# A change to a kernel

A Trainium2 kernel in raw Bass. Each change is traced through the code before it is run; then its result is given, and at the end why.

## The inputs

The reference program's inputs, by name, type and shape:

~~~text
x: float32 [3125, 256]
src: int32 [50000]
dst: int32 [50000]
edge_attr_2: float32 [50000, 2]
L0_gnn_W1: float32 [256, 128]
L0_gnn_b1: float32 [128]
L0_gnn_W2: float32 [128, 256]
L0_gnn_b2: float32 [256]
L1_gnn_W_forward: float32 [64, 256]
L1_gnn_W_reverse: float32 [64, 256]
L1_gnn_attn_forward: float32 [1, 4, 64]
L2_gnn_W0: float32 [256, 256]
L2_gnn_al0: float32 [4, 64]
L2_gnn_ar0: float32 [4, 64]
L2_gnn_W1: float32 [256, 256]
L2_gnn_al1: float32 [4, 64]
L2_gnn_ar1: float32 [4, 64]
L2_gnn_W2: float32 [256, 256]
L2_gnn_al2: float32 [4, 64]
L2_gnn_ar2: float32 [4, 64]
L3_gnn_W: float32 [256, 256]
L3_gnn_att_src: float32 [4, 64]
L3_gnn_att_dst: float32 [4, 64]
L3_gnn_bias: float32 [256]
~~~

## The kernel

This version passes the check below. Parts that the changes do not touch are left out, as marked.

~~~python
from contextlib import ExitStack
import concourse.bass as bass
from concourse import mybir
from concourse.alu_op_type import AluOpType as ALU
ACT = mybir.ActivationFunctionType
AX = mybir.AxisListType
F32 = mybir.dt.float32
F16 = mybir.dt.float16
BF16 = mybir.dt.bfloat16
I32 = mybir.dt.int32
U32 = mybir.dt.uint32
RMAX = bass.bass_isa.ReduceOp.max
P = 128
N = 3125
E = 50000
NB = -(-N // P)
NP = NB * P
T = 392
GT = 14
G = T // GT
SLOTS = 4
RING = GT // 2
TC = T // 4
# ... lines 24 to 27 left out
H = 4
D = 64
DW = D + 1
# ... lines 31 to 34 left out
    def __init__(self, sem, n=0):
        self.sem, self.n = sem, n
    def add(self, ins, by=1):
# ... lines 38 to 45 left out
class Scope:
    def __init__(self, nc, ctx, tag):
        self.nc, self.ctx, self.tag, self.sems = nc, ctx, tag, []
        ctx.callback(self.release)
    def release(self):
        nums = sorted(x.num for x in self.sems)
        while nums:
            k = 1
            while k < len(nums) and nums[k] == nums[0] + k:
                k += 1
            self.nc.gpsimd.sem_clear(range(nums[0], nums[0] + k))
            nums = nums[k:]
        for x in self.sems:
            self.nc.release_semaphore(x)
    def sb(self, name, shape, dt):
        return self.ctx.enter_context(self.nc.sbuf_tensor(f"{self.tag}_{name}", shape, dt))
    def ps(self, name, shape, dt=F32):
        return self.ctx.enter_context(self.nc.psum_tensor(f"{self.tag}_{name}", shape, dt))
    def sem(self, name):
        self.sems.append(self.nc.alloc_semaphore(f"{self.tag}_{name}"))
        return self.sems[-1]
    def pool_dma_sem(self, name):
        return self.nc.alloc_semaphore(f"{self.tag}_{name}")
def flat(ap):
    return ap.rearrange("p a f -> p (a f)")
def spread(ap, n, width):
    return ap.rearrange("p (n o) -> p n o", o=1).to_broadcast([P, n, width])
def rows_of(ap):
    return ap.rearrange("(b p) f -> p b f", p=P)
LG = 16
NLG = 26
TILES = LG * NLG
class Records:
    def __init__(self, nc, ctx):
        self.dram = nc.dram_tensor("records", (P * TILES, 4), F32).ap()
        self.rec = ctx.enter_context(nc.sbuf_tensor("rec", [P, T, 4], F32))
        self.place = ctx.enter_context(nc.sbuf_tensor("place", [P, T], U32))
        self.tile_block = ctx.enter_context(nc.sbuf_tensor("tile_block", [P, TILES], I32))
# ... lines 84 to 91 left out
def load_nodes(nc, x, x_in, w, w_in, ident):
    with ExitStack() as ctx:
        s = Scope(nc, ctx, "load")
        zeroed, x_loaded, ident_set = s.sem("zeroed"), s.sem("x_loaded"), s.sem("ident_set")
        block = ctx.enter_context(nc.Block())
        @block.vector
        def _(dve):
            dve.memset(x[:, NB - 1, :], 0.0).then_inc(zeroed, 1)
        @block.sync
        def _(sync):
            full = (NB - 1) * P
            sync.dma_start(x[:, 0:NB - 1, :], rows_of(x_in[0:full, :])).then_inc(x_loaded, 16)
            sync.wait_ge(zeroed, 1)
            sync.dma_start(x[0:N - full, NB - 1, :], x_in[full:N, :]).then_inc(x_loaded, 16)
            sync.dma_start(w[:], w_in.rearrange("(k p) n -> p k n", p=P)).then_inc(x_loaded, 16)
            sync.wait_ge(x_loaded, 48)
        @block.gpsimd
        def _(pool):
            pool.memset(ident[:], 0.0).then_inc(ident_set, 1)
            pool.wait_ge(ident_set, 1)
            pool.affine_select(out=ident[:], in_=ident[:], compare_op=ALU.not_equal, fill=1.0, base=0,
                               pattern=[[-1, P]], channel_multiplier=1).then_inc(ident_set, 1)
            pool.wait_ge(ident_set, 2)
NG = 5
BG = NB // NG
def normalise(nc, tag, x, h, records=None):
    with ExitStack() as ctx:
# ... lines 119 to 127 left out
        block = ctx.enter_context(nc.Block())
# ... lines 129 to 131 left out
        def _(pool):
            if records is not None:
                scatter_records(pool, records, 12)
        @block.vector
        def _(dve):
            dve.memset(eps[:], 1e-5).then_inc(eps_set, 1)
            for g in range(NG + 1):
                if g < NG:
                    for b in range(g * BG, (g + 1) * BG):
                        dve.bn_stats(stats[:, b, :], x[:, b, :]).then_inc(stats_ready, 1)
                    dve.wait_ge(stats_ready, (g + 1) * BG)
                    for b in range(g * BG, (g + 1) * BG):
                        dve.bn_aggr(mv[:, b, :], stats[:, b, :]).then_inc(mv_ready, 1)
                if g >= 1:
                    at = group(g - 1)
                    dve.wait_ge(sd_ready, g)
                    dve.reciprocal(rstd[:, at], sd[:, at]).then_inc(rstd_ready, 1)
                    dve.wait_ge(rstd_ready, g)
                    dve.scalar_tensor_tensor(shift[:, at], mv[:, at, 0], -1.0, rstd[:, at], ALU.mult, ALU.mult).then_inc(shift_ready, 1)
        @block.scalar
        def _(act):
            act.wait_ge(eps_set, 1)
            for g in range(NG + 1):
                if g < NG:
                    act.wait_ge(mv_ready, (g + 1) * BG)
                    act.activation(sd[:, group(g)], mv[:, group(g), 1], ACT.Sqrt, bias=eps[:, 0:1]).then_inc(sd_ready, 1)
                if g >= 1:
                    act.wait_ge(shift_ready, g)
                    for b in range((g - 1) * BG, g * BG):
                        act.activation(h[:, b, :], x[:, b, :], ACT.Relu, bias=shift[:, b:b + 1],
# ... lines 162 to 170 stand in the diff
        raw = s.sb("raw", [P, kk * P], F32) if stacked else None
        vectors = s.sb("vectors", [P, 2, H * D], F32) if full > width else None
        products = s.sb("products", [P, 2, kk, H * D], F32) if full > width else None
        turned = s.sb("turned", [P, UN, kk * P], F32)
        bias_all = s.sb("bias_all", [P, 1, 256], F32) if biased else None
        bias_in, bias_added = s.sem("bias_in"), s.sem("bias_added")
        ps_t = s.ps("ps_t", [P, UN, 512])
        ps_o = s.ps("ps_o", [P, UN, 512])
        w_in, w_ready, w_turned, w_multiplied = s.sem("w_in"), s.sem("w_ready"), s.sem("w_turned"), s.sem("w_multiplied")
        turn_ready, turn_copied, made, taken = (s.sem(n) for n in (
            "turn_ready", "turn_copied", "made", "taken"))
        block = ctx.enter_context(nc.Block())
        @block.sync
        def _(sync):
            if biased:
                sync.dma_start(bias_all[:, 0, :], biased[1].rearrange("(a n) -> a n", a=1).to_broadcast([P, 256])).then_inc(bias_in, 16)
            if stacked:
                sync.dma_start(raw[0:64, :], stacked[0]).then_inc(w_in, 16)
                sync.dma_start(raw[64:P, :], stacked[1]).then_inc(w_in, 16)
# ... lines 190 to 198 stand in the diff
                pool.wait_ge(bias_in, 16)
                for g in range(NG):
                    rows = biased[0][:, g * BG:(g + 1) * BG, :]
                    pool.tensor_tensor(rows, rows, bias_all[:].to_broadcast([P, BG, 256]), ALU.add).then_inc(bias_added, 1)
                pool.wait_ge(bias_added, NG)
            if records is not None:
                scatter_records(pool, records, 4 if biased else 16)
        @block.tensor
        def _(pe):
            if stacked:
                pe.wait_ge(w_in, 48)
                for k in range(kk):
                    last = pe.transpose(ps_o[:, 0, k * P:(k + 1) * P], raw[:, k * P:(k + 1) * P], ident[:])
                last.then_inc(w_turned, 1)
            for n in range(NB + 2):
                if n < NB:
                    if n >= UN:
                        pe.wait_ge(turn_copied, n - UN + 1)
                    for k in range(kk):
                        last = pe.transpose(ps_t[:, n % UN, k * P:(k + 1) * P], h[:, n, k * P:(k + 1) * P], ident[:])
                    last.then_inc(turn_ready, 1)
# ... lines 220 to 234 stand in the diff
                    last.then_inc(made, 1)
        @block.scalar
        def _(act):
            for n in range(NB):
                act.wait_ge(turn_ready, n + 1)
                if n >= UN:
                    act.wait_ge(made, n - UN + 1)
                act.copy(turned[:, n % UN, :], ps_t[:, n % UN, 0:kk * P]).then_inc(turn_copied, 1)
        @block.vector
        def _(dve):
            if stacked:
                dve.wait_ge(w_turned, 1)
                dve.tensor_copy(w[:, :, 0:width], ps_o[:, 0, 0:kk * P].rearrange("p (k n) -> p k n", k=kk)).then_inc(w_ready, 1)
                dve.wait_ge(w_ready, 1)
                by_head = [P, kk, H, D]
                for k in range(2):
                    dve.tensor_tensor(products[:, k].rearrange("p c (h d) -> p c h d", h=H),
# ... lines 252 to 262 stand in the diff
                    dve.tensor_reduce(w[:, :, width + k * H:width + (k + 1) * H], products[:, k].rearrange("p c (h d) -> p c h d", h=H),
# ... lines 264 to 278 stand in the diff
        zeros_set = s.sem("zeros_set")
        block = ctx.enter_context(nc.Block())
        @block.vector
        def _(dve):
            dve.memset(zeros[:].bitcast(U32), 0).then_inc(zeros_set, 1)
        @block.scalar
        def _(act):
            act.wait_ge(zeros_set, 1)
            for q in range(ZD):
                act.dma_start(table.rearrange("(q p w) -> q p w", q=ZD, p=P)[q], zeros[:, 0:ZW]).then_inc(table_zero, 16)
def adjacency(nc, src, dst, attr, table, table_zero, zeros, room, key_rows, ident, dinv, records):
    with ExitStack() as ctx:
        s = Scope(nc, ctx, "adj")
        src_i = s.sb("src_i", [P, T], I32)
# ... lines 293 to 296 left out
        spare = s.sb("spare", [P, T], F32)
        after = s.sb("after", [P, P], BF16)
        pair = s.sb("pair", [P, 4], BF16)
        rows = s.sb("rows", [P, SLOTS, GT * P], F32)
        same = s.sb("same", [P, RING * (GT + 2), P], BF16)
        own = s.sb("own", [P, 2, RING, P], BF16)
# ... lines 303 to 312 left out
        nothing = s.sb("nothing", [P, P], BF16)
# ... lines 314 to 317 left out
        ps_t = s.ps("ps_t", [P, 4, P])
        ps_deg = s.ps("ps_deg", [P, 512])
        ps = s.ps("ps", [P, SLOTS, 512])
        at = s.sb("at", [P, T, 2], F32)
# ... lines 322 to 332 left out
        before = s.sb("before", [P, NB], F32)
# ... lines 334 to 339 left out
        attr_in, empty_set, empty_out, step_s, held_ready, held_summed, ends_ready, ends_turned, beyond_ready, beyond_summed, ranked = (
# ... lines 341 to 352 left out
        block = ctx.enter_context(nc.Block())
        @block.sync
        def _(sync):
            sync.dma_start(src_i[:], src).then_inc(edges_in, 16)
            sync.dma_start(dst_i[:], dst).then_inc(edges_in, 16)
            sync.dma_start(at[:], attr.rearrange("p (t c) -> p t c", c=2)).then_inc(attr_in, 16)
# ... lines 359 to 364 left out
            with sync.Fori(0, CELL_TURNS) as i:
                for u in range(SLOTS):
                    sync.wait_ge(row_free, i * SLOTS + u + 1)
                    sync.sem_inc(sp_pass, 1)
                    sync.dma_start(rows[:, u, :], key_rows[bass.ds((i * SLOTS + u) * GT, GT), :]
                                   .rearrange("(a t) p -> a (t p)", a=1).to_broadcast([P, GT * P])).then_inc(row_in[u], 16)
# ... lines 371 to 405 left out
        def _(pe):
# ... lines 407 to 409 left out
            for c in range(4):
                last = pe.transpose(ps_t[0:TC, c, :], key[:, c * TC:(c + 1) * TC], ident[:])
            last.then_inc(keys_turned, 1)
# ... lines 413 to 415 left out
            def rank_sums():
# ... lines 417 to 420 left out
                pe.transpose(ps_r[0:NB, 0, 0:P], records.ends[:], ident[:]).then_inc(ends_turned, 1)
# ... lines 422 to 424 left out
            def turn(i):
                for u in range(SLOTS):
# ... lines 427 to 429 left out
                    for half in range(2):
                        for r in range(RING):
# ... lines 432 to 434 left out
                            for k in range(j, GT):
                                last = pe.matmul(ps[:, u, 2 * k:2 * k + 2], same[:, r * GT + k, :], equal,
                                                 start=(j == 0 and k == 0), stop=False, skip_group_check=True)
                            if r < RING - 1:
                                last.then_inc(same_used, 1)
                        last.then_inc(same_used, 1)
# ... lines 441 to 446 left out
                    last.then_inc(counted, 1)
# ... lines 448 to 610 left out
TURN = CS * CBLK
# ... lines 612 to 617 left out
        ps = s.ps("ps", [P, TURN, 512])
# ... lines 619 to 622 left out
        block = ctx.enter_context(nc.Block())
        tab = table.rearrange("(b p) d -> p b d", p=P)
        @block.gpsimd
        def _(pool):
            scatter_records(pool, records, 88)
        @block.sync
        def _(sync):
            with sync.Fori(0, TURNS) as i:
                for u in range(CS):
                    sync.wait_ge(chunk_free, i * CS + u + 1)
                    sync.sem_inc(sp_pass, 1)
                    sync.dma_start(cols[:, u], tab[:, :, bass.ds((i * CS + u) * CW, CW)]).then_inc(chunk_in[u], 16)
            sync.wait_ge(chunk_free, TURNS * CS + 1)
            sync.dma_start(cols[:, 0, :, 0:P], tab[:, :, TURNS * TURN * P:NB * P]).then_inc(chunk_in[0], 16)
# ... lines 637 to 658 left out
        def _(dve):
            dve.sem_inc(bank_free, TURN)
            step = Count(dve_step)
            with dve.Fori(0, TURNS) as i:
                step.enter(i, TURN * per)
                for bank in range(TURN):
                    dve.wait_ge(summed, i * TURN + bank + 1)
                    emit(dve, bass.ds(i * TURN + bank, 1), ps[:, bank, :], step, tensors)
                    dve.sem_inc(bank_free, 1)
                step.leave(TURNS)
            dve.wait_ge(summed, NB)
            emit(dve, slice(NB - 1, NB), ps[:, 0, :], step, tensors)
# ... lines 671 to 673 left out
        rest = s.sb("rest", [P, NB, width], F32)
        step, hi_done, mid_done = s.sem("step"), s.sem("hi_done"), s.sem("mid_done")
        block = ctx.enter_context(nc.Block())
        groups = [slice(g * BG, (g + 1) * BG) for g in range(NG)]
        @block.gpsimd
        def _(pool):
            scatter_records(pool, records, 8)
        @block.vector
        def _(dve):
            for b in groups:
                dve.tensor_tensor(scaled[:, b, :], feats[:, b, :], spread(dinv[:, b], BG, width), ALU.mult).then_inc(step, 1)
            for g, b in enumerate(groups):
                dve.wait_ge(hi_done, g + 1)
                dve.tensor_tensor(rest[:, b, :], scaled[:, b, :], parts[:, b, 0:width], ALU.subtract).then_inc(step, 1)
            for g, b in enumerate(groups):
                dve.wait_ge(mid_done, g + 1)
                dve.tensor_tensor(parts[:, b, 2 * width:], rest[:, b, :], parts[:, b, width:2 * width], ALU.subtract).then_inc(step, 1)
            dve.wait_ge(step, 3 * NG)
        @block.scalar
        def _(act):
            for g, b in enumerate(groups):
                act.wait_ge(step, g + 1)
                act.copy(parts[:, b, 0:width], scaled[:, b, :]).then_inc(hi_done, 1)
            for g, b in enumerate(groups):
                act.wait_ge(step, NG + g + 1)
                act.copy(parts[:, b, width:2 * width], rest[:, b, :]).then_inc(mid_done, 1)
# ... lines 700 to 702 left out
        scaled = s.sb("scaled", [P, NB, width], F32)
        parts = s.sb("parts", [P, NB, 3 * width], BF16)
        next_parts = s.sb("next_parts", [P, NB, 3 * width], BF16)
        bias_all = s.sb("bias_all", [P, width], F32)
        bias_in = s.sem("bias_in")
# ... lines 708 to 710 left out
            def _(sync):
                sync.dma_start(bias_all[:], bias.rearrange("(a n) -> a n", a=1).to_broadcast([P, width])).then_inc(bias_in, 16)
                sync.wait_ge(bias_in, 16)
# ... lines 714 to 742 left out
BANKS = 6
# ... lines 744 to 751 left out
        block = ctx.enter_context(nc.Block())
        @block.sync
        def _(sync):
            sync.dma_start(rows_of(node_rows), rows[:]).then_inc(written, 16)
            sync.wait_ge(written, 16)
        @block.gpsimd
        def _(pool):
            scatter_records(pool, records, 4)
def edge_layer(nc, records, node_rows, ident, x):
    with ExitStack() as ctx:
# ... lines 762 to 792 left out
        ps = s.ps("ps", [P, BANKS, 512])
# ... lines 794 to 799 left out
        block = ctx.enter_context(nc.Block())
        @block.sync
        def _(sync):
            sync.wait_ge(records.scattered, T * 16)
            sync.dma_start(rec[:], records.dram.rearrange("(p j) c -> p j c", p=P)).then_inc(rec_in, 16)
        @block.gpsimd
        def _(pool):
            pool.iota(number_i[:], pattern=[[1, P]], base=0, channel_multiplier=0).then_inc(number_set, 1)
            scatter_records(pool, records, T)
            pool.wait_ge(rec_in, 16)
            for g in range(NLG):
                u = g % ROWS_RING
                if g >= ROWS_RING:
                    pool.wait_ge(row_free, g - ROWS_RING + 1)
                for k in range(LG):
                    j = g * LG + k
                    pool.indirect_dma_start(out=row[:, u, k, :], out_offset=None, in_=node_rows,
                                            in_offset=bass.IndirectOffsetOnAxis(rec[:, j, 0:1].bitcast(U32), 0),
                                            bounds_check=NP - 1).then_inc(gathered[u], 16)
# ... lines 819 to 885 left out
        def _(dve):
# ... lines 887 to 892 left out
            def own():
# ... lines 894 to 901 left out
            dve.tensor_scalar(away_from[:], rec[:, :, 1], -1.0, None, ALU.mult).then_inc(hot_const, 1)
# ... lines 903 to 922 left out
            def scores(g):
# ... lines 924 to 932 left out
                if g >= 1:
                    dve.wait_ge(turned, g)
                dve.tensor_reduce(top[:], score[:, v].rearrange("p k h -> p h k"), AX.X, ALU.max).then_inc(top_ready, 1)
            def best_so_far(g):
                dve.wait_ge(turned, g + 1)
                link(dve.tensor_reduce(new[:, g % 2:g % 2 + 1], ps_m[0:H, 0, 0:P], AX.X, ALU.max))
                link(dve.tensor_tensor(best[:, g + 1:g + 2], new[:, g % 2:g % 2 + 1], best[:, g:g + 1], ALU.max))
                dve.tensor_scalar(diag[:, g % 2, :], ident[0:H, 0:H], best[:, g + 1:g + 2], None, ALU.mult).then_inc(diag_ready, 1)
            def relative(g):
# ... lines 942 to 946 left out
                dve.tensor_tensor(low[:, v], score[:, v], m_all[:, g:g + 1, :].to_broadcast([P, LG, H]), ALU.subtract).then_inc(low_ready, 1)
                if g >= 1:
                    dve.tensor_tensor(fall[:, g, :], m_all[:, g - 1, :], m_all[:, g, :], ALU.subtract).then_inc(grow_ready, 1)
            def products(g):
# ... lines 951 to 953 left out
                items = [P, 2, H, D]
                for k in (slice(k, k + 2) for k in range(0, LG, 2)):
                    dve.tensor_tensor(heads[:, k, :, 0:D], msg[:, v, k, :].rearrange("p k (o d) -> p k o d", o=1).to_broadcast(items),
                                      heads[:, k, :, D:DW].to_broadcast(items), ALU.mult).then_inc(value_ready, 1)
            def blocks_of(g):
                _, at = nc.values_load_multi_w_load_instructions(records.tile_block[0:1, g * LG:(g + 1) * LG],
                                                                 engines=(mybir.EngineType.DVE,), min_val=0, max_val=NB - 1)
                return at
            def add(g, k, at):
# ... lines 963 to 970 left out
                dve.tensor_tensor(place, place, ps[:, j % BANKS, 0:MW], ALU.add).then_inc(bank_free, 1)
                dve.wait_ge(bank_free, j + 1)
            for g in range(NLG):
                at = blocks_of(g - 1) if g >= 1 else None
# ... lines 975 to 989 left out
            at = blocks_of(NLG - 1)
# ... lines 991 to 1015 left out
            for g in range(NG):
                b = slice(BG * g, BG * (g + 1))
                do(dve.tensor_tensor(x[:, b, :].rearrange("p b (h d) -> p b h d", h=H), x[:, b, :].rearrange("p b (h d) -> p b h d", h=H),
                                     heads[:, b, :, 0:D], ALU.add))
            own()
def attention_messages(nc, a, x, h, ident, records):
    node_rows = nc.dram_tensor("node_rows", (NP, F1), F32).ap()
    normalise(nc, "n1", x, h, records)
    with ExitStack() as ctx:
        rows = ctx.enter_context(nc.sbuf_tensor("l1_rows", [P, NB, F1], F32))
        project(nc, "pl", h, 2, None, 2 * D, rows, ident, (a["L1_gnn_W_forward"], a["L1_gnn_W_reverse"]),
                shared=a["L1_gnn_attn_forward"], records=records)
        source_rows(nc, rows, node_rows, records)
    edge_layer(nc, records, node_rows, ident, x)
HW = 3 * DW
WIDTHS = [4] * 4 + [3] * 3
WIDE = 4
CHUNKS = len(WIDTHS)
FIRST = [sum(WIDTHS[:i]) for i in range(CHUNKS + 1)]
GB = max(WIDTHS)
GC = GB * P
ITEMS = CHUNKS * H
SIZES = [4] * 4 + [3] * 3
UB = max(SIZES)
NU = len(SIZES)
UNITS = [(sum(SIZES[:q]), SIZES[q]) for q in range(NU)]
MASKS = 4
GROUPS = [(0, 8), (8, 16), (16, NB)]
LAST_UNIT = [1, 3, 6]
REACH = 80.0
TINY = 1e-37
# ... lines 1047 to 1055 stand in the diff
        cen = s.sb("cen", [P, NB, H], F32)
        z = s.sb("z", [P, NB, H], F32)
# ... lines 1058 to 1091 stand in the diff
            def do(ins):
                step.add(ins)
# ... lines 1094 to 1106 stand in the diff
            link(dve.scalar_tensor_tensor(mid[:], ext_all[:, 0:4], -REACH, mid[:], ALU.add, ALU.max))
            mid_all = mid[:].rearrange("p (o h) -> p o h", o=1).to_broadcast([P, NB, H])
            do(dve.tensor_tensor(cen[:], el, mid_all, ALU.subtract))
            assert step.n == CEN
            link(dve.tensor_tensor(z[:], er, mid_all, ALU.add))
            link(dve.tensor_scalar(z2[:], z[:], 0.2, None, ALU.mult))
            link(dve.tensor_tensor(top[:], z[:], z2[:], ALU.max))
            do(dve.tensor_tensor(z[:], z[:], top[:], ALU.subtract))
# ... lines 1115 to 1161 stand in the diff
                if 1 <= n <= 10:
                    rest_of(n - 1)
# ... lines 1164 to 1181 stand in the diff
        self.er = s.sb("er", [P, 2, GC], F32)
        self.col_in = [s.sem(f"col_in{g}") for g in range(len(GROUPS))]
        self.er_in = [s.sem(f"er_in{k}") for k in range(2)]
        self.tab = table.rearrange("(b p) d -> p b d", p=P)
        self.er_v = er_rows.rearrange("(b h) p -> h b p", h=H)
    def load_cols(self, sync, g, i):
        lo, hi = GROUPS[g]
        sync.dma_start(self.cols[:, lo:hi, 0:WIDTHS[i] * P], self.tab[:, lo:hi, FIRST[i] * P:FIRST[i + 1] * P]).then_inc(self.col_in[g], 16)
    def load_er(self, sync, n):
        i, k = divmod(n, H)
        sync.dma_start(self.er[:, n % 2, 0:WIDTHS[i] * P].rearrange("p (b q) -> p b q", b=WIDTHS[i]),
                       self.er_v[k:k + 1, FIRST[i]:FIRST[i + 1], :].to_broadcast([P, WIDTHS[i], P])).then_inc(self.er_in[n % 2], 16)
def attend(nc, tag, columns, t, parts, h, ident, residual, loops=None, last_x=None):
    with ExitStack() as ctx:
        s = Scope(nc, ctx, tag)
        cols, er, col_in, er_in = columns.cols, columns.er, columns.col_in, columns.er_in
        side = s.sb("side", [P, MASKS, UB, GC], F16)
        pos = s.sb("pos", [P, MASKS, UB, GC], F16)
        taken = s.sb("taken", [P, 2, GB, 2 * HW], F32)
        total = s.sb("total", [P, GB, DW], F32)
        bound = s.sb("bound", [P, GB], F32)
        rden = s.sb("rden", [P, GB], F32)
        eye = s.sb("eye", [P, P], F16) if loops is not None else None
        ps = s.ps("ps", [P, 2 * GB, 512])
        side_ready, pos_ready, masks_ready, masks_free, evacuated, taken_free, looped, finished, step_s, pe_pass = (
            s.sem(n) for n in ("side_ready", "pos_ready", "masks_ready", "masks_free", "evacuated", "taken_free", "looped",
                               "finished", "step", "pe_pass"))
        block = ctx.enter_context(nc.Block())
        @block.sync
        def _(sync):
            for n in range(ITEMS):
                i, k = divmod(n, H)
                if k == H - 1 and i + 1 < CHUNKS:
                    for g, (lo, hi) in enumerate(GROUPS):
                        sync.wait_ge(masks_ready, n * NU + LAST_UNIT[g] + 1)
                        columns.load_cols(sync, g, i + 1)
                if n + 2 < ITEMS:
                    sync.wait_ge(side_ready, (n + 1) * NU)
                    columns.load_er(sync, n + 2)
        @block.tensor
        def _(pe):
            pe.sem_inc(masks_free, MASKS)
            def item(n, k, nblk):
                pe.wait_ge(evacuated, n + 1)
                pe.sem_inc(pe_pass, 1)
                for q, (b0, nb) in enumerate(UNITS):
# ... lines 1228 to 1230 left out
                    for b in range(b0, b0 + nb):
                        for j in range(nblk):
# ... lines 1233 to 1235 left out
                            last = pe.matmul(bank[:, HW:2 * HW], side[:, slot, b - b0, j * P:(j + 1) * P], parts[:, b, 1, k, :],
                                             start=False, stop=(b == NB - 1), skip_group_check=True)
                    last.then_inc(masks_free, 1)
# ... lines 1239 to 1245 left out
        def _(act):
            def evacuate(n):
# ... lines 1248 to 1250 left out
                act.copy(taken[:, n % 2, 0:nblk, :], ps[:, GB * (n % 2):GB * (n % 2) + nblk, 0:2 * HW]).then_inc(evacuated, 1)
            act.sem_inc(evacuated, 2)
            for n in range(ITEMS):
                k, width = n % H, WIDTHS[n // H] * P
                act.wait_ge(er_in[n % 2], (n // 2 + 1) * 16)
                for q, (b0, nb) in enumerate(UNITS):
                    slot = (n * NU + q) % MASKS
                    act.wait_ge(masks_free, n * NU + q + 1)
                    for b in range(b0, b0 + nb):
                        last = act.activation(side[:, slot, b - b0, 0:width], er[:, n % 2, 0:width], ACT.Sigmoid,
                                              bias=t["elb"][:, b, k:k + 1], scale=STEEP)
                    last.then_inc(side_ready, 1)
# ... lines 1263 to 1266 left out
        def _(dve):
            step = Count(step_s)
            own = Count(looped)
# ... lines 1270 to 1283 left out
            def scale(n):
                rows, at, k, nblk = places(n)
                dve.wait_ge(step.sem, step.n)
                step.add(dve.tensor_tensor(third(n, 0), third(n, 0), spread(t["vs"][:, k, rows, :].rearrange("p b s -> p (b s)"), 2 * nblk, DW), ALU.mult))
            def both(n):
                rows, at, k, nblk = places(n)
# ... lines 1290 to 1292 left out
            def invert(n):
                rows, at, k, nblk = places(n)
# ... lines 1295 to 1298 left out
            def divide(n):
                rows, at, k, nblk = places(n)
# ... lines 1301 to 1304 left out
            def add(n):
                rows, at, k, nblk = places(n)
# ... lines 1307 to 1311 left out
            def positive(n, q):
# ... lines 1313 to 1315 left out
                if k == 0:
# ... lines 1317 to 1319 left out
                    if loops is not None:
# ... lines 1321 to 1323 left out
                        dve.wait_ge(own.sem, own.n)
                dve.wait_ge(side_ready, n * NU + q + 1)
                dve.tensor_tensor(pos[:, slot, 0:nb, 0:width], cols[:, b0:b0 + nb, 0:width], side[:, slot, 0:nb, 0:width], ALU.mult).then_inc(pos_ready, 1)
            def negative(n, q):
# ... lines 1328 to 1330 left out
                dve.tensor_tensor(side[:, slot, 0:nb, 0:width], cols[:, b0:b0 + nb, 0:width], pos[:, slot, 0:nb, 0:width],
                                  ALU.subtract).then_inc(masks_ready, 1)
            dve.sem_inc(taken_free, 2)
            if loops is not None:
                own.add(dve.tensor_copy(eye[:], ident[:]))
                dve.wait_ge(own.sem, own.n)
# ... lines 1337 to 1347 left out
            for part in (both, invert, divide, add):
                part(ITEMS - 2)
            for part in (add_middle, add_low, scale, both, invert, divide, add):
                part(ITEMS - 1)
            dve.wait_ge(step.sem, step.n)
            if loops is None:
                if last_x is not None:
                    dve.scalar_tensor_tensor(last_x[:], h[:], 0.0, last_x[:], ALU.max, ALU.add).then_inc(finished, 1)
                else:
                    dve.tensor_scalar(h[:], h[:], 0.0, None, ALU.max).then_inc(finished, 1)
                dve.wait_ge(finished, 1)
def gat_layer(nc, tag, table, er_rows, h, ident, weights, att_src, att_dst, residual, x=None, bias=None, last_x=None):
    with ExitStack() as ctx:
        s = Scope(nc, ctx, tag)
        t = {k: s.sb(k, [P, NB, H], F32) for k in ("elb", "u", "u2")}
        t["er_el"] = s.sb("er_el", [P, 2, NB, H], F32)
# ... lines 1364 to 1375 stand in the diff
    table = cells[0:NP * NP].rearrange("(s d) -> s d", d=NP)
    key_rows = nc.dram_tensor("key_rows", (T, P), F32).ap()
    er_rows = nc.dram_tensor("er_rows", (NB * H, P), F32).ap()
    with ExitStack() as ctx:
        x = ctx.enter_context(nc.sbuf_tensor("x", [P, NB, 256], F32))
        h = ctx.enter_context(nc.sbuf_tensor("h", [P, NB, 256], F32))
        ident = ctx.enter_context(nc.sbuf_tensor("ident", [P, P], F32))
        c_rec = ctx.enter_context(ExitStack())
        records = Records(nc, c_rec)
        with ExitStack() as c0:
            dinv = c0.enter_context(nc.sbuf_tensor("dinv", [P, NB], F32))
            f1 = c0.enter_context(nc.sbuf_tensor("f1", [P, NB, 128], F32))
            with ExitStack() as c1:
                zeros = c1.enter_context(nc.sbuf_tensor("zeros", [P, ZW + ZW % 2], F16))
                w1 = c1.enter_context(nc.sbuf_tensor("w1", [P, 2, 128], F32))
                table_zero = nc.alloc_semaphore("table_zero")
                load_nodes(nc, x, a["x"], w1, a["L0_gnn_W1"], ident)
                zero_table(nc, zeros, cells, table_zero)
                normalise(nc, "n0", x, h)
                project(nc, "p0", h, 2, None, 128, f1, ident, None, w1)
                adjacency(nc, a["src"], a["dst"], a["edge_attr_2"], cells, table_zero, zeros, h, key_rows, ident, dinv, records)
            gcn_layers(nc, table, f1, 128, dinv, a["L0_gnn_b1"], records)
            project(nc, "p1", f1, 1, a["L0_gnn_W2"], 256, x, ident, added=True, biased=(x, a["L0_gnn_b2"]), records=records)
        attention_messages(nc, a, x, h, ident, records)
        c_rec.close()
        normalise(nc, "n2", x, h)
        for n in range(3):
            gat_layer(nc, f"g{n}", table, er_rows, h, ident, a[f"L2_gnn_W{n}"], a[f"L2_gnn_al{n}"], a[f"L2_gnn_ar{n}"], n < 2,
# ... lines 1404 to 1407 left out
def store(nc, x, out):
    with ExitStack() as ctx:
        s = Scope(nc, ctx, "store")
        stored = s.sem("stored")
        with nc.Block() as block:
            @block.sync
            def _(sync):
                full = (NB - 1) * P
                sync.dma_start(rows_of(out[0:full, :]), x[:, 0:NB - 1, :]).then_inc(stored, 16)
                sync.dma_start(out[full:N, :], x[0:N - full, NB - 1, :]).then_inc(stored, 16)
                sync.wait_ge(stored, 32)
# ... lines 1419 to 1433 left out
~~~

## The check

Each version is built for the chip and then run in the instruction-level simulator with its race detector on. The run must end, and the outputs must be finite and agree with the reference within bounds. A version can fail by a data race, a semaphore race, a deadlock, NaN or inf, wrong values, a read of memory that it has not written, or a refusal by the build. The simulator fills memory that was never written with NaN and refuses most reads of bytes that still belong to an earlier tile.

## Change 1, to the kernel above

~~~diff
--- before.py
+++ after.py
@@ -162,9 +162,9 @@
                                        scale=rstd[:, b:b + 1]).then_inc(h_done, 1)
             act.wait_ge(h_done, NB)
 UN = 4
-def project(nc, tag, h, kk, weights, width, out, ident, stacked=None, loaded=None, attention=None, shared=None,
+def project(nc, tag, h, kk, weights, width, out, ident, stacked=None, loaded=None, shared=None,
             added=False, biased=None, records=None):
-    full = width + (2 * H if attention or shared is not None else 0)
+    full = width + (2 * H if shared is not None else 0)
     with ExitStack() as ctx:
         s = Scope(nc, ctx, tag)
         w = loaded if loaded is not None else s.sb("w", [P, kk, full], F32)
@@ -190,9 +190,6 @@
                 sync.dma_start(vectors[:, 0, :], shared.rearrange("o h d -> o (h d)").to_broadcast([P, H * D])).then_inc(w_in, 16)
             elif loaded is None:
                 sync.dma_start(w[:, :, 0:width], weights.rearrange("(k p) n -> p k n", p=P)).then_inc(w_in, 16)
-            if attention:
-                for k in range(2):
-                    sync.dma_start(vectors[:, k, :], attention[k].rearrange("h (o d) -> o (h d)", o=1).to_broadcast([P, width])).then_inc(w_in, 16)
         @block.gpsimd
         def _(pool):
             if biased:
@@ -220,15 +217,13 @@
                 if n == 1:
                     if stacked:
                         pe.wait_ge(w_ready, 3)
-                    elif attention:
-                        pe.wait_ge(w_ready, 2)
                     elif loaded is None:
                         pe.wait_ge(w_in, 16)
                 if n >= 2:
                     b = n - 2
                     pe.wait_ge(turn_copied, b + 1)
                     if b >= UN:
-                        pe.wait_ge(taken, (b - UN + 1) * (2 if attention else 1))
+                        pe.wait_ge(taken, b - UN + 1)
                     for k in range(kk):
                         last = pe.matmul(ps_o[:, b % UN, 0:full], turned[:, b % UN, k * P:(k + 1) * P], w[:, k, :],
                                          start=(k == 0), stop=(k == kk - 1))
@@ -252,11 +247,6 @@
                                       w[:, :, k * D:(k + 1) * D].rearrange("p c (o d) -> p c o d", o=1).to_broadcast(by_head),
                                       vectors[:, 0, :].rearrange("p (o h d) -> p o h d", o=1, h=H).to_broadcast(by_head),
                                       ALU.mult).then_inc(w_multiplied, 1)
-            if attention:
-                dve.wait_ge(w_in, 48)
-                for k in range(2):
-                    dve.tensor_tensor(products[:, k], w[:, :, 0:width], vectors[:, k:k + 1, :].to_broadcast([P, kk, width]),
-                                      ALU.mult).then_inc(w_multiplied, 1)
             if full > width:
                 for k in range(2):
                     dve.wait_ge(w_multiplied, k + 1)
@@ -264,15 +254,12 @@
                                       AX.X, ALU.add).then_inc(w_ready, 1)
             for n in range(NB):
                 dve.wait_ge(made, n + 1)
-                own = width if attention else full
                 if added:
                     dve.wait_ge(bias_added, n // BG + 1)
-                    dve.tensor_tensor(out[:, n, 0:own], out[:, n, 0:own], ps_o[:, n % UN, 0:own], ALU.add).then_inc(taken, 1)
+                    dve.tensor_tensor(out[:, n, 0:full], out[:, n, 0:full], ps_o[:, n % UN, 0:full], ALU.add).then_inc(taken, 1)
                 else:
-                    dve.tensor_copy(out[:, n, 0:own], ps_o[:, n % UN, 0:own]).then_inc(taken, 1)
-                if attention:
-                    dve.tensor_copy(attention[2][:, :, n, :], ps_o[:, n % UN, width:full].rearrange("p (k h) -> p k h", k=2)).then_inc(taken, 1)
-            dve.wait_ge(taken, NB * (2 if attention else 1))
+                    dve.tensor_copy(out[:, n, 0:full], ps_o[:, n % UN, 0:full]).then_inc(taken, 1)
+            dve.wait_ge(taken, NB)
 def zero_table(nc, zeros, table, table_zero):
     with ExitStack() as ctx:
         s = Scope(nc, ctx, "zero")
@@ -1047,9 +1034,17 @@
 STEEP = 2.0 ** 60
 assert FIRST[CHUNKS] == NB and sum(SIZES) == NB and (H * NU) % MASKS == 0
 assert set(WIDTHS[:WIDE]) == {WIDTHS[0]} and set(WIDTHS[WIDE:]) == {WIDTHS[WIDE]}
-def attention_terms(nc, tag, ident, t, er_rows):
+def gat_terms(nc, tag, h, weights, att_src, att_dst, t, parts, er_rows, columns, ident, x=None, bias=None):
+    full = 256 + 2 * H
     with ExitStack() as ctx:
         s = Scope(nc, ctx, tag)
+        turned = s.sb("turned", [P, NB, 256], F32)
+        w = s.sb("w", [P, 2, full], F32)
+        whole = s.sb("whole", [P, 3, 5, H, DW], F32)
+        spare = whole[:].rearrange("p a b h d -> p (a b h d)")
+        vectors = spare[:, 0:512].rearrange("p (v n) -> p v n", v=2)
+        products = spare[:, 512:1536].rearrange("p (v k n) -> p v k n", v=2, k=2)
+        bias_all = s.sb("bias_all", [P, 1, 256], F32) if x is not None else None
         ext = s.sb("ext", [P, 12], F32)
         ext_all = s.sb("ext_all", [P, 8], F32)
         mid = s.sb("mid", [P, H], F32)
@@ -1058,34 +1053,91 @@
         z2 = s.sb("z2", [P, NB, H], F32)
         top = s.sb("top", [P, NB, H], F32)
         er_t = s.sb("er_t", [P, P], F32)
-        ps = s.ps("ps", [P, 512])
-        step_s, ext_ready, ext_done, er_turned, er_copied, er_out, exps = (s.sem(n) for n in (
-            "step", "ext_ready", "ext_done", "er_turned", "er_copied", "er_out", "exps"))
+        first_sign = s.sb("first_sign", [P, 1], F32)
+        ps_t = s.ps("ps_t", [P, 4, 256])
+        ps_e = s.ps("ps_e", [P, 512])
+        ps_o = s.ps("ps_o", [P, 10, 256])
+        (w_in, bias_in, w_multiplied, w_ready, turn_ready, turn_copied, terms_made, terms_copied, features_made, bias_added, step_s,
+         ext_ready, ext_done, er_turned, er_copied, er_out, exps) = (s.sem(n) for n in (
+             "w_in", "bias_in", "w_multiplied", "w_ready", "turn_ready", "turn_copied", "terms_made", "terms_copied", "features_made",
+             "bias_added", "step", "ext_ready", "ext_done", "er_turned", "er_copied", "er_out", "exps"))
+        scaled, column_set, hi_done, rest_done, mid_done, lo_done, sign_loaded = (
+            s.sem(n) for n in ("scaled", "column_set", "hi_done", "rest_done", "mid_done", "lo_done", "sign_loaded"))
         er, el = t["er_el"][:, 0], t["er_el"][:, 1]
         elb, u, u2, vs = (t[k] for k in ("elb", "u", "u2", "vs"))
+        items = [(g, side) for g in range(5) for side in range(2)]
+        CEN, ZV, Z2V = 7, 11, 12
         block = ctx.enter_context(nc.Block())
+        def part(n, j):
+            g, side = items[n]
+            return parts[:, 5 * g:5 * g + 5, side, :, j * DW:(j + 1) * DW]
         @block.sync
         def _(sync):
+            sync.dma_start(w[:, :, 0:256], weights.rearrange("(k p) n -> p k n", p=P)).then_inc(w_in, 16)
+            for v, att in enumerate((att_dst, att_src)):
+                sync.dma_start(vectors[:, v, :], att.rearrange("h (o d) -> o (h d)", o=1).to_broadcast([P, 256])).then_inc(w_in, 16)
+            if x is not None:
+                sync.dma_start(bias_all[:, 0, :], bias.rearrange("(a n) -> a n", a=1).to_broadcast([P, 256])).then_inc(bias_in, 16)
+            for g in range(len(GROUPS)):
+                columns.load_cols(sync, g, 0)
             sync.wait_ge(er_copied, 1)
             sync.dma_start(er_rows, er_t[0:NB * H, :]).then_inc(er_out, 16)
             sync.wait_ge(er_out, 16)
+            columns.load_er(sync, 0)
+            columns.load_er(sync, 1)
         @block.gpsimd
         def _(pool):
             pool.wait_ge(ext_ready, 1)
             pool.partition_all_reduce(ext_all[:], ext[:, 0:8], P, RMAX).then_inc(ext_done, 1)
         @block.tensor
         def _(pe):
-            pe.transpose(ps[0:NB * H, 0:P], er.rearrange("p b h -> p (b h)"), ident[:]).then_inc(er_turned, 1)
-        CEN, ZV, Z2V = 7, 11, 12
+            for n in range(NB + BEHIND):
+                if n < NB:
+                    if n >= 4:
+                        pe.wait_ge(turn_copied, n - 3)
+                    pe.transpose(ps_t[:, n % 4, 0:P], h[:, n, 0:P], ident[:])
+                    pe.transpose(ps_t[:, n % 4, P:2 * P], h[:, n, P:2 * P], ident[:]).then_inc(turn_ready, 1)
+                if n >= BEHIND:
+                    b = n - BEHIND
+                    if b == 0:
+                        pe.wait_ge(w_ready, 2)
+                    pe.wait_ge(turn_copied, b + 1)
+                    for k in range(2):
+                        last = pe.matmul(ps_e[:, b * 2 * H:(b + 1) * 2 * H], turned[:, b, k * P:(k + 1) * P], w[:, k, 256:full],
+                                         start=(k == 0), stop=(k == 1))
+            last.then_inc(terms_made, 1)
+            for b in range(NB):
+                if b >= 10 and b % 5 == 0:
+                    pe.wait_ge(scaled, 2 * (b // 5 - 1))
+                for k in range(2):
+                    last = pe.matmul(ps_o[:, b % 10, :], turned[:, b, k * P:(k + 1) * P], w[:, k, 0:256], start=(k == 0), stop=(k == 1))
+                if b % 5 == 4:
+                    last.then_inc(features_made, 1)
+                if b == 4:
+                    pe.wait_ge(terms_copied, 1)
+                    pe.transpose(ps_e[0:NB * H, 256:256 + P], er.rearrange("p b h -> p (b h)"), ident[:]).then_inc(er_turned, 1)
         @block.scalar
         def _(act):
+            for n in range(NB):
+                act.wait_ge(turn_ready, n + 1)
+                act.copy(turned[:, n, :], ps_t[:, n % 4, :]).then_inc(turn_copied, 1)
             act.wait_ge(step_s, CEN)
             act.activation(u[:], cen[:], ACT.Exp).then_inc(exps, 1)
             act.activation(u2[:], cen[:], ACT.Exp, scale=0.2).then_inc(exps, 1)
             act.wait_ge(step_s, Z2V)
             act.activation(vs[:, :, :, 0], z[:].rearrange("p b h -> p h b"), ACT.Exp).then_inc(exps, 1)
             act.activation(vs[:, :, :, 1], z2[:].rearrange("p b h -> p h b"), ACT.Exp).then_inc(exps, 1)
+            for n in range(11):
+                if n < 10:
+                    act.wait_ge(scaled, n + 1)
+                    act.wait_ge(column_set, n + 1)
+                    act.copy(part(n, 0), whole[:, n % 3]).then_inc(hi_done, 1)
+                if n >= 1:
+                    act.wait_ge(rest_done, n)
+                    act.copy(part(n - 1, 1), whole[:, (n - 1) % 3]).then_inc(mid_done, 1)
             act.wait_ge(exps, 4)
+            act.activation(first_sign[:], elb[:, 0, 0:1], ACT.Sigmoid).then_inc(sign_loaded, 1)
+            act.wait_ge(sign_loaded, 1)
         @block.vector
         def _(dve):
             step = Count(step_s)
@@ -1094,13 +1146,28 @@
             def link(ins):
                 step.add(ins)
                 dve.wait_ge(step.sem, step.n)
+            dve.wait_ge(w_in, 48)
+            for v in range(2):
+                dve.tensor_tensor(products[:, v], w[:, :, 0:256], vectors[:, v:v + 1, :].to_broadcast([P, 2, 256]), ALU.mult).then_inc(w_multiplied, 1)
+            for v in range(2):
+                dve.wait_ge(w_multiplied, v + 1)
+                dve.tensor_reduce(w[:, :, 256 + v * H:256 + (v + 1) * H], products[:, v].rearrange("p c (h d) -> p c h d", h=H),
+                                  AX.X, ALU.add).then_inc(w_ready, 1)
+            if x is not None:
+                dve.wait_ge(bias_in, 16)
+                for g in range(NG):
+                    rows = x[:, g * BG:(g + 1) * BG, :]
+                    dve.tensor_tensor(rows, rows, bias_all[:].to_broadcast([P, BG, 256]), ALU.add).then_inc(bias_added, 1)
+            dve.wait_ge(terms_made, 1)
+            dve.tensor_copy(t["er_el"][:], ps_e[:, 0:NB * 2 * H].rearrange("p (b v h) -> p v b h", v=2, h=H)).then_inc(terms_copied, 1)
+            dve.wait_ge(terms_copied, 1)
             by_head = el.rearrange("p b h -> p h b")
             do(dve.tensor_reduce(ext[:, 0:4], by_head, AX.X, ALU.max))
             link(dve.tensor_reduce(ext[:, 8:12], by_head, AX.X, ALU.min))
             dve.tensor_scalar(ext[:, 4:8], ext[:, 8:12], -1.0, None, ALU.mult).then_inc(ext_ready, 1)
             do(dve.tensor_scalar(elb[:], el, STEEP, None, ALU.mult))
             dve.wait_ge(er_turned, 1)
-            dve.tensor_copy(er_t[0:NB * H, :], ps[0:NB * H, 0:P]).then_inc(er_copied, 1)
+            dve.tensor_copy(er_t[0:NB * H, :], ps_e[0:NB * H, 256:256 + P]).then_inc(er_copied, 1)
             dve.wait_ge(ext_done, 1)
             link(dve.tensor_tensor(mid[:], ext_all[:, 0:4], ext_all[:, 4:8], ALU.subtract))
             link(dve.tensor_scalar(mid[:], mid[:], 0.5, None, ALU.mult))
@@ -1115,47 +1182,26 @@
             assert step.n == ZV
             do(dve.tensor_tensor(z2[:], z2[:], top[:], ALU.subtract))
             assert step.n == Z2V
-            dve.wait_ge(step.sem, step.n)
-def weighted_features(nc, tag, feat, t, parts, columns):
-    with ExitStack() as ctx:
-        s = Scope(nc, ctx, tag)
-        whole = s.sb("whole", [P, 2, 5, H, DW], F32)
-        rest = s.sb("rest", [P, 2, 5, H, DW], F32)
-        first_sign = s.sb("first_sign", [P, 1], F32)
-        scaled, column_set, hi_done, rest_done, mid_done, lo_done, sign_loaded = (
-            s.sem(n) for n in ("scaled", "column_set", "hi_done", "rest_done", "mid_done", "lo_done", "sign_loaded"))
-        block = ctx.enter_context(nc.Block())
-        items = [(g, side) for g in range(5) for side in range(2)]
-        @block.sync
-        def _(sync):
-            columns.load_er(sync, 0)
-            for g in range(len(GROUPS)):
-                columns.load_cols(sync, g, 0)
-            columns.load_er(sync, 1)
-        def part(n, j):
-            g, side = items[n]
-            return parts[:, 5 * g:5 * g + 5, side, :, j * DW:(j + 1) * DW]
-        @block.vector
-        def _(dve):
             def column(n):
                 g, side = items[n]
-                w = t["u"] if side == 0 else t["u2"]
-                if n >= 2:
-                    dve.wait_ge(hi_done, n - 1)
-                    dve.wait_ge(rest_done, n - 1)
-                b = slice(5 * g, 5 * g + 5)
-                dve.tensor_tensor(whole[:, n % 2, :, :, 0:D].rearrange("p b h d -> p (b h) d"), feat[:, b, :].rearrange("p b (h d) -> p (b h) d", h=H),
-                                  spread(w[:, b, :].rearrange("p b h -> p (b h)"), 5 * H, D), ALU.mult).then_inc(scaled, 1)
-                dve.tensor_copy(whole[:, n % 2, :, :, D], w[:, 5 * g:5 * g + 5, :]).then_inc(column_set, 1)
+                weight = u if side == 0 else u2
+                dve.wait_ge(features_made, g + 1)
+                dve.wait_ge(exps, side + 1)
+                if n >= 3:
+                    dve.wait_ge(lo_done, n - 2)
+                dve.tensor_tensor(whole[:, n % 3, :, :, 0:D].rearrange("p b h d -> p (b h) d"),
+                                  ps_o[:, 5 * (g % 2):5 * (g % 2) + 5, :].rearrange("p b (h d) -> p (b h) d", h=H),
+                                  spread(weight[:, 5 * g:5 * g + 5, :].rearrange("p b h -> p (b h)"), 5 * H, D), ALU.mult).then_inc(scaled, 1)
+                dve.tensor_copy(whole[:, n % 3, :, :, D], weight[:, 5 * g:5 * g + 5, :]).then_inc(column_set, 1)
             def rest_of(n):
                 dve.wait_ge(hi_done, n + 1)
-                if n >= 2:
-                    dve.wait_ge(mid_done, n - 1)
-                    dve.wait_ge(lo_done, n - 1)
-                dve.tensor_tensor(rest[:, n % 2], whole[:, n % 2], part(n, 0), ALU.subtract).then_inc(rest_done, 1)
+                dve.wait_ge(column_set, n + 1)
+                dve.tensor_tensor(whole[:, n % 3], whole[:, n % 3], part(n, 0), ALU.subtract).then_inc(rest_done, 1)
             def low(n):
                 dve.wait_ge(mid_done, n + 1)
-                dve.tensor_tensor(part(n, 2), rest[:, n % 2], part(n, 1), ALU.subtract).then_inc(lo_done, 1)
+                dve.wait_ge(rest_done, n + 1)
+                dve.tensor_tensor(part(n, 2), whole[:, n % 3], part(n, 1), ALU.subtract).then_inc(lo_done, 1)
+            dve.wait_ge(w_ready, 2)
             for n in range(12):
                 if n < 10:
                     column(n)
@@ -1164,18 +1210,10 @@
                 if n >= 2:
                     low(n - 2)
             dve.wait_ge(lo_done, 10)
-        @block.scalar
-        def _(act):
-            for n in range(11):
-                if n < 10:
-                    act.wait_ge(scaled, n + 1)
-                    act.wait_ge(column_set, n + 1)
-                    act.copy(part(n, 0), whole[:, n % 2]).then_inc(hi_done, 1)
-                if n >= 1:
-                    act.wait_ge(rest_done, n)
-                    act.copy(part(n - 1, 1), rest[:, (n - 1) % 2]).then_inc(mid_done, 1)
-            act.activation(first_sign[:], t["elb"][:, 0, 0:1], ACT.Sigmoid).then_inc(sign_loaded, 1)
-            act.wait_ge(sign_loaded, 1)
+            dve.wait_ge(step.sem, step.n)
+            if x is not None:
+                dve.wait_ge(bias_added, NG)
+BEHIND = 8
 class Columns:
     def __init__(self, s, table, er_rows):
         self.cols = s.sb("cols", [P, NB, GC], F16)
@@ -1364,12 +1402,7 @@
         t["vs"] = s.sb("vs", [P, H, NB, 2], F32)
         parts = s.sb("parts", [P, NB, 2, H, HW], BF16)
         columns = Columns(s, table, er_rows)
-        with ExitStack() as inner:
-            feat = h if x is not None else inner.enter_context(nc.sbuf_tensor(tag + "_feat", [P, NB, 256], F32))
-            project(nc, tag + "p", h, 2, weights, 256, feat, ident, attention=(att_dst, att_src, t["er_el"]),
-                    biased=(x, bias) if x is not None else None)
-            attention_terms(nc, tag + "t", ident, t, er_rows)
-            weighted_features(nc, tag + "w", feat, t, parts, columns)
+        gat_terms(nc, tag + "t", h, weights, att_src, att_dst, t, parts, er_rows, columns, ident, x, bias)
         attend(nc, tag + "a", columns, t, parts, h, ident, residual, x, last_x)
 def program(nc, a, out):
     cells = nc.dram_tensor("table", (TAB,), F16).ap()
~~~

### Trace

1. Hunks in order.
- `project`: the `attention` parameter and its branches go; `taken` counts become `b - UN + 1` and `NB`.
- New `gat_terms` merges projection, `attention_terms` and `weighted_features` in one block. New SBUF: `turned` [P,25,256], `w` [P,2,264], `whole` [P,3,5,4,65] with `vectors` and `products` aliased into it, `bias_all`.
- New PSUM: `ps_t` [P,4,256], `ps_e` [P,512], `ps_o` [P,10,256]. New semaphores include `terms_made`, `terms_copied`, `features_made`.
- Sync: weight loads, `load_cols`, and `load_er` after `er_out`.
- PE: transposes, term matmuls into `ps_e`, feature matmuls into `ps_o`, the `er` transpose into `ps_e[..., 256:384]`.
- ACT: copies into `turned`, the exps, hi and mid copies, `first_sign`.
- DVE: attention weights, bias add, `er_el` copy, `column`, `rest_of`, `low` on three slots of `whole`.
- `BEHIND = 8`; `gat_layer` calls `gat_terms`.

2. `project`. The remaining callers (p0, p1, pl) never passed `attention`. For them `own` was `full` and the multiplier was 1, so the counts are unchanged.

3. PSUM layout. The Trainium skill, PSUM — Partial Sum Buffer, gives 8 banks of 2 KiB per partition. `ps_t` is 4 × 1 KiB = 2 banks, `ps_e` 1 bank, `ps_o` 10 × 1 KiB = 5 banks: 8 banks, 16384 bytes, exactly full. Each slot is 256 fp32, half a bank. The passing `project` uses `[P, UN, 512]`, a whole bank per slot. With a bank-aligned start, `ps_t` slots 0 and 1 share one bank and slots 2 and 3 the other; `ps_o` slots pair as (0,1), (2,3), (4,5), (6,7), (8,9).

4. SBUF in bytes per partition. Outer: `x` 25600, `h` 25600, `ident` 512 = 51712. `gat_layer`: elb, u, u2 1200, `er_el` 800, `vs` 800, `parts` 25·2·4·195·2 = 78000, `er` 2·512·4 = 4096, `cols` 25·512·2 = 25600 if its dtype F16 holds as printed; sum 110496. `gat_terms`: `turned` 25600, `w` 2112, `whole` 3·1300·4 = 15600, `bias_all` 1024, `ext` 48, `ext_all` 32, `mid` 16, cen, z, z2, top 1600, `er_t` 512, `first_sign` 4 = 46548. Total 208756, against about 208 KiB = 212992. It fits by about 4,000 bytes before alignment. The old peak, `feat` 25600 plus `whole` and `rest` 20800 on the same base, was about 46400, nearly equal. No refusal for space follows.

5. `ps_t` between PE and ACT. PE for n < 4 has no wait before `pe.transpose(ps_t[:, n % 4, 0:P], ...)`. For n ≥ 4 it waits `turn_copied >= n - 3`. ACT waits `turn_ready >= n + 1`, then reads `ps_t[:, n % 4, :]`.
- n = 0: PE writes slot 0, columns 0..255 of the first bank, and raises `turn_ready` to 1. ACT starts the copy of slot 0.
- n = 1: PE writes slot 1, columns 256..511 of the same bank, all 128 partitions, with no wait at all.
- Does any line keep this write apart from ACT's read of slot 0? The first PE wait on `turn_copied` is at n = 4, for value 1. The waits on `w_ready` and `turn_copied >= b + 1` start at n = 8. Nothing orders the two.
- n = 13: PE writes slot 1 after `turn_copied >= 10`; the wait in the matmul part of trip 12 needs only 5. ACT's copy of trip 12 reads slot 0 and is the 13th increment, so it may be running.
- n = 24: PE writes slot 0 after `turn_copied >= 21`, which covers trip 20. Trip 21's copy reads slot 1 of the same bank and is the 22nd increment, so it is not covered.
The same PSUM page states that two engines on one bank and quadrant at once collide even at disjoint columns, and that the guard must go by bank and quadrant, not by address. The waits here guard the slot's address only. This is a bank conflict from the second trip on.

6. `ps_e`. The term matmuls write columns `b*8..b*8+7`, 0..199. Each pair has `start=(k == 0)`, which clears bits, not data, and each group ends before the next begins, so the sums stand. Matmuls complete in program order, so `terms_made` on the last one covers all. DVE waits on it, copies into `er_el`, and raises `terms_copied`. PE waits `terms_copied >= 1` before the transpose into 256..383 with 100 partitions. DVE reads it after `er_turned`. This bank is used by one engine at a time.

7. `ps_o`. Group g writes slots 5(g%2)..5(g%2)+4. `column(n)` waits `features_made >= g + 1`.
- b = 0..9 has no wait on `scaled`. Group 0 reads slot 4, and b = 5 writes slot 5 in the same bank. PE reaches b = 5 right after the `er` transpose, while `column(0)` still needs `exps`, but no semaphore orders them.
- b = 10 waits `scaled >= 2` (items 0, 1) and writes slots 0..4. b = 14 writes slot 4 while `column(2)` and `column(3)` read slots 5..9. Slot 4 and slot 5 share a bank, and the wait does not cover items 2 and 3.
- b = 15 waits 4, b = 20 waits 6: the addresses are safe, the shared bank is not.
A second bank conflict, later than the one in step 5.

8. Aliases in `whole`. `vectors` is elements 0..511, `products` 512..1535: slot 0 and the start of slot 1. The reduces raise `w_ready` to 2, and `dve.wait_ge(w_ready, 2)` stands before `column(0)`. The reduces in turn waited on `w_multiplied`, which ends the reads of `vectors`. Closed.

9. Three slots of `whole`. `column(3)` waits `lo_done >= 1`; `low(0)` was issued in trip 2 after `mid_done >= 1`, so ACT's reads of slot 0 are done too. `column(9)` waits 7, which is `low(6)`, slot 0 again. `rest_of(n)` subtracts in place after `hi_done >= n + 1`, which implies `scaled`. `low(n)` waits on `rest_done`. `u`, `u2` are covered by `exps >= side + 1`.

10. Cycles. DVE waits `er_turned`; PE needs `terms_copied`, which DVE raised earlier. ACT reaches the exps after 25 copies that depend on PE only, and PE's `w_ready` depends only on DVE and on sync's loads, which wait for nothing. `step` counts are 2 reduces, `elb`, 3 links, `cen` = 7 = CEN. `first_sign` reads `elb`, step 3, covered by `wait_ge(step_s, CEN)`. `load_er` follows `er_out >= 16`. No deadlock appears.

11. Weighing. Values, counts, space and slot reuse by address hold. Two unordered same-bank pairs remain: PE writing `ps_t` slot 1 against ACT reading slot 0 at n = 1, present on every schedule, and PE against DVE on `ps_o` slots 4 and 5. The first is met first, at the start of layer g0. The forecast is a data race by PSUM bank conflict; a pass would need a detector that tracks PSUM by address only.

Verdict before the run: it fails with a data race (chance of passing: 15 in 100).

### Result

The version failed with a data race.

~~~text
PsumBankConflict: PSUM bank conflict (core 0): Activation READ(g0t_ps_t) and the earlier PE WRITE(g0t_ps_t) both use PSUM bank 0, partitions 0-31, and nothing orders them: the earlier instruction is PE instruction #5707 and engine Activation is only synchronized with PE instructions through #5705.
Prior Instruction I-21876 :  PE Matmult out=[dt.float32@g0t_ps_t_set+384:[[1024, 128], [1, 128]]] in=[dt.float32@ident_set:[[128, 128], [1, 128]], dt.float32@h_set+384:[[6400, 128], [1, 128]]] start_tensor_calc=True stop_tensor_calc=True is_transpose=True tile_size=(128, 128) tile_position=(0, 0)  update:S[g0t_turn_ready]++1
Current Instruction I-22078 : ACT TensorCopy wait:S[g0t_turn_ready]>=1 out=[dt.float32@g0t_turned_set:[[6400, 128], [1, 256]]] in=[dt.float32@g0t_ps_t_set:[[1024, 128], [1, 256]]]  update:S[g0t_turn_copied]++1
~~~

## Trying a fix

Step 5 found it: the message's PE write at `g0t_ps_t` +384 is slot 1's second transpose (#5707), unordered against the Activation read of slot 0, which follows only #5705. Bank-wide slots cure this; step 7's `ps_o` pair needs `column` to await the next group.

~~~diff
--- before.py
+++ after.py
@@ -1055,5 +1055,5 @@
         er_t = s.sb("er_t", [P, P], F32)
         first_sign = s.sb("first_sign", [P, 1], F32)
-        ps_t = s.ps("ps_t", [P, 4, 256])
+        ps_t = s.ps("ps_t", [P, 2, 512])
         ps_e = s.ps("ps_e", [P, 512])
         ps_o = s.ps("ps_o", [P, 10, 256])
@@ -1094,8 +1094,8 @@
             for n in range(NB + BEHIND):
                 if n < NB:
-                    if n >= 4:
-                        pe.wait_ge(turn_copied, n - 3)
-                    pe.transpose(ps_t[:, n % 4, 0:P], h[:, n, 0:P], ident[:])
-                    pe.transpose(ps_t[:, n % 4, P:2 * P], h[:, n, P:2 * P], ident[:]).then_inc(turn_ready, 1)
+                    if n >= 2:
+                        pe.wait_ge(turn_copied, n - 1)
+                    pe.transpose(ps_t[:, n % 2, 0:P], h[:, n, 0:P], ident[:])
+                    pe.transpose(ps_t[:, n % 2, P:2 * P], h[:, n, P:2 * P], ident[:]).then_inc(turn_ready, 1)
                 if n >= BEHIND:
                     b = n - BEHIND
@@ -1121,5 +1121,5 @@
             for n in range(NB):
                 act.wait_ge(turn_ready, n + 1)
-                act.copy(turned[:, n, :], ps_t[:, n % 4, :]).then_inc(turn_copied, 1)
+                act.copy(turned[:, n, :], ps_t[:, n % 2, 0:256]).then_inc(turn_copied, 1)
             act.wait_ge(step_s, CEN)
             act.activation(u[:], cen[:], ACT.Exp).then_inc(exps, 1)
@@ -1186,5 +1186,5 @@
                 g, side = items[n]
                 weight = u if side == 0 else u2
-                dve.wait_ge(features_made, g + 1)
+                dve.wait_ge(features_made, min(g + 2, 5))
                 dve.wait_ge(exps, side + 1)
                 if n >= 3:
~~~

Each `ps_t` slot now fills a bank, reused only after its copy; PSUM stays at 2 + 1 + 5 banks. Group g of `ps_o` is read after group g + 1 is written, and group g + 2 waits for `scaled` to reach 2(g + 1), so reads and writes alternate. The new wait could have closed a cycle, but group g + 1 needs only group g - 1 scaled. A fault hidden behind the first is the remaining risk. Chance of passing: 85 in 100.

The patched version passed the check.

It was not run on a chip. The patch cures the fault: each `ps_t` slot fills a bank. The `ps_t` and `ps_o` hunks were run only together. For groups 0 and 2, step 7's pair needs only the next group's first slot, slot 5, written before the read, while `min(g + 2, 5)` awaits that whole group. For groups 1 and 3 the shared slot 4 is the last that the next group writes, so putting that write first means awaiting the whole group. The last group awaits only itself. The patch gives up overlap of feature matmuls with `column` reads and shortens the `ps_t` ring to two slots.

## Why change 1 failed

The rule comes from the Trainium skill, PSUM — Partial Sum Buffer: two engines on one bank and quadrant collide even at disjoint columns, so the guard goes by bank and quadrant. In `project`, `[P, UN, 512]` made each slot a whole bank, so waits on slots guarded banks too.

A chip would be harmed whenever the accesses overlap: status 1004 and mostly wrong reads (not run).

The trace in hindsight. The forecast was right. Step 5 decided it, resting on the half-bank slots of step 3; its n = 1 case is the pair in the message. The message bears out the bank-aligned start assumed in step 3 for `ps_t` and shows that the detector tracks banks, the doubt left in step 11. The build accepted the space; the sum of step 4 recounts to 208756 but covers printed allocations only. Step 7 needs `ps_o` bank-aligned as well, and that follows: with `ps_t` starting at bank 0, `ps_e` and `ps_o` fill the other six banks exactly. The message names only the `ps_t` pair, and the patched version orders that pair as well, so no run showed it by itself.

To carry over. When a change shrinks PSUM ring slots below 512 fp32 columns or packs groups side by side, map each slot to its bank. Then check that the waits order any two accesses by different engines to that bank in one quadrant, reads against reads included, and not just those to the reused address.
